# A change to a kernel

A Trainium2 kernel in raw Bass. Each change is traced through the code before it is run; then its result is given, and at the end why.

## The inputs

From the reference program:

~~~python
kernel_name = 'mk_prb_d2_jaxref_r8_d1cbe7'
~~~

The reference program's inputs, by name, type and shape:

~~~text
L0_attn_tokens: float32 [8, 512, 128]
L0_attn_wq: float32 [8, 128, 64]
L0_attn_wk: float32 [8, 128, 64]
L0_attn_wv: float32 [8, 128, 64]
L0_attn_wo: float32 [8, 64, 128]
L0_attn_w_lr: float32 [128, 2]
L0_attn_w_target: float32 [128, 128]
L0_attn_w_gates: float32 [128, 8]
L0_attn_rms_w: float32 [128]
L0_ffn_gate_w: float32 [16, 128]
L0_ffn_gate_bias: float32 [16]
L0_ffn_w1: float32 [16, 64, 128]
L0_ffn_w2: float32 [16, 128, 64]
L0_ffn_w3: float32 [16, 64, 128]
L0_ffn_ws1: float32 [64, 128]
L0_ffn_ws2: float32 [128, 64]
L0_ffn_ws3: float32 [64, 128]
L1_attn_Wq: float32 [128, 128]
L1_attn_Wk: float32 [128, 128]
L1_attn_Wv: float32 [128, 128]
L1_attn_Wo: float32 [128, 128]
L1_ffn_Wqkv: float32 [6, 128, 3072]
L1_ffn_q_scale: float32 [6, 64]
L1_ffn_k_scale: float32 [6, 64]
L1_ffn_Wo: float32 [6, 1024, 128]
L1_ffn_ln_g: float32 [6, 128]
L1_ffn_ln_b: float32 [6, 128]
L1_ffn_W1: float32 [6, 128, 682]
L1_ffn_b1: float32 [6, 682]
L1_ffn_W2: float32 [6, 341, 128]
L1_ffn_b2: float32 [6, 128]
~~~

## The kernel

This version passes the check below. Parts that the changes do not touch are left out, as marked.

~~~python
from contextlib import ExitStack
import numpy as np
import concourse.bass as bass
from concourse import mybir
F32 = mybir.dt.float32
BF16 = mybir.dt.bfloat16
ALU = mybir.AluOpType
ACT = mybir.ActivationFunctionType
AX = mybir.AxisListType
P = 128
D = 128
B, N = 8, 512
T = N // P
NEG = -1.0e30
BANKS, BANK = 8, 512
H0, E0 = 8, 64
PAIRS0 = H0 * E0 // P
EXPERTS, INTER, GROUPS, TOPK, TOPG = 16, 64, 4, 4, 2
CH0 = EXPERTS * INTER // P
H1, E1 = 16, 8
HG = 4
DEPTH, HL, EL, WIN = 6, 16, 64, 32
INNER = HL * EL
PAIRSL = INNER // P
DI = int(D * 4 * 2 / 3)
CW = [114, 114, 113]
QK_SCALE = 8.0
LN_EXP = "natural_log_exp_and_others"
TINY = 2.0 ** 24
LN_TINY_HALF = 12.0 * float(np.log(2.0))
class Steps:
    def __init__(self, sem, keys, past=()):
        self.sem, self.keys, self.past = sem, list(keys), set(past)
        self.at = {k: n + 1 for n, k in enumerate(self.keys)}
        self.n = len(self.keys)
        assert len(self.at) == self.n
        self.sent = 0
    def prime(self, eng, but=0):
        if self.n > but:
            eng.sem_inc(self.sem, self.n - but)
        self.sent = self.n - but
    def value(self, it, key):
        return (it + 1) * self.n + self.at[key]
    def before(self, it, key):
        return it * self.n + self.at[key]
    def wait(self, eng, it, key):
        if key not in self.past:
            eng.wait_ge(self.sem, self.value(it, key))
    def wait_before(self, eng, it, key):
        if key not in self.past:
            eng.wait_ge(self.sem, self.before(it, key))
    def done(self, ins, key):
        assert self.keys[self.sent % self.n] == key, (key, self.keys[self.sent % self.n])
        self.sent += 1
        ins.then_inc(self.sem, 1)
def settle(eng, passed):
    eng.sem_inc(passed, 1)
class Ring:
    def __init__(self, filled, slots, banks=BANKS):
        self.steps = Steps(filled, [key for key, _ in slots])
        self.banks = banks
        self.index = {key: n for n, (key, _) in enumerate(slots)}
        self.readers = [r for _, r in slots]
    def bank(self, key):
        return self.index[key] % self.banks
    def take(self, pe, it, key):
        n = self.index[key]
        if n >= self.banks:
            for steps, k in self.readers[n - self.banks]:
                steps.wait(pe, it, k)
        else:
            last = max(m for m in range(len(self.readers)) if m % self.banks == n % self.banks)
            for steps, k in self.readers[last]:
                steps.wait_before(pe, it, k)
        return self.bank(key)
    def freed(self, key):
        n = self.index[key]
        if n >= self.banks:
            return [(steps, steps.n + steps.at[k]) for steps, k in self.readers[n - self.banks] if k not in steps.past]
        last = max(m for m in range(len(self.readers)) if m % self.banks == n % self.banks)
        return [(steps, steps.at[k]) for steps, k in self.readers[last] if k not in steps.past]
    def take_both(self, pe, it, keys, also=()):
        latest = {}
        for steps, at in [*also, *(one for key in keys for one in self.freed(key))]:
            latest[steps] = max(at, latest.get(steps, at))
        for steps, at in latest.items():
            pe.wait_ge(steps.sem, it * steps.n + at)
        return [self.bank(key) for key in keys]
    def full(self, eng, it, key):
        self.steps.wait(eng, it, key)
        return self.bank(key)
class Chain:
    def __init__(self, eng, sem, n, once=False):
        self.eng, self.sem, self.n, self.sent, self.once = eng, sem, n, 0, once
    def link(self, it, ins):
        ins.then_inc(self.sem, 1)
        self.sent += 1
        self.eng.wait_ge(self.sem, self.sent if self.once else it * self.n + self.sent)
    def end(self):
        assert self.sent == self.n, self.sent
        self.sent = 0
PARITIES = 2
WK = 2 * WIN
MOVES = [6, 8, 8, 8]
def turn(t):
    return [("t", t, j) for j in range(4)]
def score(t):
    return [("sa", t)] + [("s", t, p) for p in range(PARITIES)]
def turn_probs(t):
    return [("pt", t, k) for k in range(2)]
def output(t):
    return [("oa", t)] + [("o", t, p) for p in range(PARITIES)]
def hidden_chunks():
    return [(a, c) for c in range(3) for a in ("gate", "up")]
def step(name):
    kind, *at = name.split(".")
    return (kind, *(int(n) for n in at))
BODY = [step(name) for name in """
# ... lines 119 to 127 left out
OF_LAST = (turn(3) + turn_probs(2) + score(3) + [("w", 3)] + output(2) + turn_probs(3) + output(3)
           + [("y",), ("xt",), ("xn",)] + hidden_chunks() + [("y2",)])
TRIPS = DEPTH * B
class Shared:
    def __init__(self, nc, ctx):
        def sb(name, shape, dt=F32):
            return ctx.enter_context(nc.sbuf_tensor(name, shape, dt))
# ... lines 135 to 141 left out
        self.passed = ctx.enter_context(nc.semaphore("passed"))
        self.state = sb("state", [P, B + 1, N + 1])
        self.psum = [ctx.enter_context(nc.psum_tensor(f"psum{b}", [P, BANK], F32)) for b in range(BANKS)]
def routing():
    return [("rt", k) for k in range(ROUTE)]
def expert_chunks(chunks):
    return [step for c in chunks for step in
            ([("h1", c), ("h3", c), ("g", c - 1)] if c else [("h1", c), ("h3", c)])]
def projections():
    return [(a, p) for p in range(PAIRS0) for a in "qk"] + [("v", t) for t in range(T)]
# ... lines 152 to 165 left out
def narrow_heads(r, scores):
    s = scores + [[]] * (T - 1 - len(scores))
    return (s[0] + [("bt", r, 0)] + s[1] + [("bt", r, 1), ("bp", r, 0)] + s[2]
            + [("bt", r, 2), ("bp", r, 1), ("bp", r, 2), ("bp", r, 3), ("oe", r)])
def scores_of(r):
    return [[("bs", r, i)] for i in reversed(range(1, T))]
def flat(parts):
    return [step for part in parts for step in part]
ROUTE = 13
# ... lines 175 to 177 left out
RANKS = 4
ACC = BANKS - 1
QUAD = 4
SPLIT = {**{n + 1: [("rt", n)] for n in range(ROUTE)}, 14: [("nx", 0)], 15: [("nx", 1)], 16: [("nx", 2)]}
EXPERT = ([("gs",), ("h1", 0), ("h3", 0), ("h1", 1), ("ag",), ("h3", 1), ("cq", 0), ("g", 0), ("ab",), ("h1", 2), ("h3", 2),
           ("g", 1), ("cq", 1)] + expert_chunks(range(3, CH0)) + [("h1", CH0), ("g", CH0 - 1), ("h3", CH0)]
          + [("xt",), ("tt",), ("y",)])
FIRST = [("nx", 0), ("nx", 1), ("nx", 2), ("xt",), ("tt",)]
HEAD = [("gr",)] + projections() + wide_heads(SPLIT) + EXPERT
NARROW_IN = [("x1t",), ("q1",), ("k1",), ("v1",)] + flat(scores_of(0)) + [("bn", 0)]
NARROW = (narrow_heads(0, scores_of(1)) + [("bn", 1)]
          + narrow_heads(1, scores_of(2)) + [("bo", 0), ("bn", 2)]
          + narrow_heads(2, scores_of(3)) + [("bo", 1), ("bn", 3)])
NARROW_OUT = [("bo", 3), ("ot",), ("y1",)]
LAST = [("ln",)] + NARROW_IN + NARROW + narrow_heads(3, []) + [("bo", 2)] + NARROW_OUT
PROJECTED = projections()
LOOP = ([("ln",)] + PROJECTED[:6] + [("gr",)] + PROJECTED[6:7] + [("x1t",)] + PROJECTED[7:9] + [("q1",), ("k1",)]
# ... lines 195 to 197 left out
class Buffers0:
    def __init__(self, nc, ctx):
        def sb(name, shape, dt=F32):
            return ctx.enter_context(nc.sbuf_tensor(name, shape, dt))
        GR = H0 + EXPERTS
# ... lines 203 to 241 left out
        self.const_loaded, self.const_made = (ctx.enter_context(nc.semaphore(n)) for n in ("const_loaded", "const_made"))
def pass0(nc, io, sh, ctx):
    buf = Buffers0(nc, ctx)
    for order, trips, first, name in ((FIRST, 1, 0, "n"), (HEAD, 1, 0, "h"), (LOOP, B - 1, 1, "m"), (LAST, 1, B, "l")):
        with ExitStack() as inner:
            mixed_layer(nc, io, sh, buf, inner, order, trips, first, name)
def mixed_layer(nc, io, sh, buf, ctx, order, trips, first, name):
# ... lines 249 to 264 left out
    GR = H0 + EXPERTS
    has = set(order)
    def sem(what):
        return ctx.enter_context(nc.semaphore(what + "_" + name))
    EVERY = set(FIRST) | set(LOOP)
    def steps(what, step_of):
        found = lambda keys: [x for x in map(step_of, keys) if x is not None]
        keys = found(order)
        return Steps(sem(what) if keys else None, keys, set(found(EVERY)) - set(keys))
    def named(**kinds):
        return lambda key: kinds.get(key[0])
    def placed(*kinds):
        return lambda key: key if key[0] in kinds else None
    def each(kind, n):
        keys = [(key[1:], x) for key in order if key[0] == kind for x in range(n)]
        past = {(key[1:], x) for key in EVERY if key[0] == kind for x in range(n)} - set(keys)
        return keys, past
    def counted(what, kind, n):
        keys, past = each(kind, n)
        return Steps(sem(what) if keys else None, keys, past)
# ... lines 285 to 311 left out
    link, rlink, passed = sem("link"), sem("rlink"), sh.passed
# ... lines 313 to 343 left out
    def chunk(c):
        return P if c < CH0 else INTER
    def unit(n):
        p, i = divmod(n, T)
        return p, i, (i + 1) * P
# ... lines 349 to 351 left out
    ALL_LOADED = 16 * (len(loads) + 7)
    ALL_MADE = 11
    opening = order is FIRST
    tokens = "s (t p) d -> p (s t) d"
    def each_trip(eng, body):
        if trips == 1:
            body(0, first)
        else:
            with eng.Fori(0, trips) as it:
                body(it, it + first)
    with nc.Block() as block:
        @block.sync
        def _(sp):
            if opening:
                sp.dma_start(xin[:, :, :], io["x"][0:1].rearrange(tokens, p=P)).then_inc(x_loaded, 16)
                for dst, what in loads:
                    sp.dma_start(dst[tuple(slice(None) for _ in dst.shape)], io[what]).then_inc(const_loaded, 16)
                sp.dma_start(wgr[:, 0:H0], io["wgates"]).then_inc(const_loaded, 16)
                sp.dma_start(wgr[:, H0:GR], io["wroute"]).then_inc(const_loaded, 16)
                sp.dma_start(gbias[:, :], io["gbias"].partition_broadcast(P)).then_inc(const_loaded, 16)
                sp.dma_start(tie16[:, :, :], io["tie16"].partition_broadcast(P)).then_inc(const_loaded, 16)
                sp.dma_start(tie4[:, :, :], io["tie4"].partition_broadcast(P)).then_inc(const_loaded, 16)
                sp.dma_start(w2[:, 0:CH0, :], io["w2"]).then_inc(const_loaded, 16)
                sp.dma_start(w2[0:INTER, CH0, :], io["ws2"]).then_inc(const_loaded, 16)
                return
            if ("y1",) in has:
                sp.sem_inc(stored, 16)
            def body(it, s):
                if ("y",) in has:
                    normed.wait_before(sp, it, "xn")
                    settle(sp, passed)
                    following = slice(1, 2) if trips == 1 else bass.ds((s + 1) % B, 1)
                    sp.dma_start(xin[:, :, :], io["x"][following].rearrange(tokens, p=P)).then_inc(x_loaded, 16)
                    moved.wait_before(sp, it, "x1")
                    settle(sp, passed)
                    own = slice(0, 1) if trips == 1 else bass.ds(s, 1)
                    sp.dma_start(xr[:, :, :], io["x"][own].rearrange(tokens, p=P)).then_inc(xr_loaded, 16)
                if ("y1",) in has:
                    moved.wait(sp, it, "sum")
                    settle(sp, passed)
                    done = slice(B - 1, B) if trips == 1 else bass.ds(s - 1, 1)
                    sp.dma_start(io["sums"][done].rearrange(tokens, p=P), sumout[:, :, :]).then_inc(stored, 16)
            each_trip(sp, body)
            if ("y1",) in has:
                sp.wait_ge(stored, 16 * trips + 16)
        @block.gpsimd
        def _(pool):
            if not opening:
                return
            for dst, value in ((eps5[:, :], 1e-5), (epst[:, :], float(np.finfo(np.float32).eps)),
                               (sh.lnt[:, :], LN_TINY_HALF), (v1a[:, :, :, :], 0.0), (nm[:, :, :, :], 0.0),
                               (gain[:, :, :, :], 0.0), (state[:, :, :], 0.0)):
                nc.gpsimd.memset(dst, value).then_inc(const_made, 1)
            pool.wait_ge(const_made, 7)
            nc.gpsimd.memset(v1a[:, :, :, E1:E1 + 1], 1.0).then_inc(const_made, 1)
            pool.wait_ge(const_loaded, ALL_LOADED)
            nc.gpsimd.tensor_copy(identb[:, :], ident[:, :]).then_inc(const_made, 1)
            nc.gpsimd.tensor_copy(maskc[:, :], buf.maskc_f[:, :]).then_inc(const_made, 1)
            nc.gpsimd.tensor_copy(sh.maskw[:, :, :], buf.maskw_f[:, :, :]).then_inc(const_made, 1)
        @block.tensor
        def _(pe):
# ... lines 413 to 417 left out
            def take(it, *keys, also=()):
                return [psum[b] for b in ring.take_both(pe, it, keys, also)]
            def turn4(it, key, src):
                ps, = take(it, key)
                for t in range(T):
                    last = nc.tensor.transpose(ps[:, t * P:(t + 1) * P], src(t), ident[:, :])
                ring.steps.done(last, key)
            def product(it, key, lhsT, rhs, m=P):
                ps, = take(it, key)
                ring.steps.done(nc.tensor.matmul(ps[0:m, :], lhsT, rhs, start=True, stop=True), key)
            def free_acc(it, out):
                if out in before_out:
                    evicted.wait(pe, it, before_out[out])
                else:
                    evicted.wait_before(pe, it, ("oc", PAIRS0 - 1))
# ... lines 433 to 634 left out
            def body(it, s):
                for key in order:
                    fill(it, key)
# ... lines 638 to 647 left out
            def full(it, key):
                return psum[ring.full(act, it, key)]
            def rsqrt(it, key, out, tmp, src, scale, eps):
                chain.link(it, nc.scalar.activation(tmp, src, ACT.Ln, bias=eps[:, 0:1], scale=scale))
                rooted.done(nc.scalar.activation(out, tmp, ACT.Exp, scale=-0.5), key)
# ... lines 653 to 727 left out
            def body(it, s):
                for key in order:
                    read(it, key)
                chain.end()
            each_trip(act, body)
        @block.vector
        def _(dve):
# ... lines 735 to 741 left out
            V = nc.vector
# ... lines 743 to 745 left out
            def full(it, key):
                return psum[ring.full(dve, it, key)]
            def moments(it, src, stats, mv, key):
                for t in range(T):
                    last = V.bn_stats(stats[:, t, :], src[:, t, :])
                chain.link(it, last)
                settle(dve, passed)
                for t in range(T):
                    last = V.bn_aggr(mv[:, t, :], stats[:, t, :])
                measured.done(last, key)
            def normalize(it, dst, src, mv, scale, key, root, norm):
                measured.wait(dve, it, key)
                rooted.wait(dve, it, root)
                for t in range(T):
                    last = V.tensor_scalar(dst[:, t, :], src[:, t, :], mv[:, t, 0:1], scale[:, t:t + 1],
                                           ALU.subtract, ALU.mult)
                normed.done(last, norm)
            def rank(it, values, gt, eq, tie, out, n):
                other = values.unsqueeze(2).to_broadcast([P, T, n, n])
                own = values.unsqueeze(3).to_broadcast([P, T, n, n])
                V.tensor_tensor(gt, other, own, ALU.is_gt)
                yield
                chain.link(it, V.tensor_tensor(eq, other, own, ALU.is_equal))
                yield
                chain.link(it, V.tensor_tensor(eq, eq, tie[:, :, :].unsqueeze(1).to_broadcast([P, T, n, n]), ALU.mult))
                yield
                chain.link(it, V.tensor_tensor(gt, gt, eq, ALU.add))
                yield
                chain.link(it, V.tensor_reduce(out[:, :, :], gt, AX.X, ALU.add))
# ... lines 775 to 797 left out
            def work(it, s, key):
# ... lines 799 to 824 left out
                elif kind == "rt":
                    if at[0] == 0:
                        moved.wait(dve, it, "sig")
                        settle(dve, passed)
                        pieces["route"] = route(it)
                    next(pieces["route"], None)
                elif kind == "as":
                    p, i, nk = unit(at[0])
# ... lines 833 to 838 left out
                elif kind == "gs":
# ... lines 840 to 842 left out
                    wide = [P, T, PAIRS0, H0]
                    moved.done(V.tensor_tensor(gain[:, :, :, 0:H0], rsum[:, :, :].unsqueeze(2).to_broadcast(wide),
                                               sig[:, :, 0:H0].unsqueeze(2).to_broadcast(wide), ALU.mult), "gain")
                elif kind == "ab":
                    for p in range(PAIRS0):
                        evicted.wait(dve, it, ("oc", p))
                        settle(dve, passed)
                        gained.done(V.tensor_tensor(oT[:, p, :], full(it, (*key, p))[:, :], oT[:, p, :], ALU.mult), (at, p))
                elif key == ("h3", CH0):
                    m = chunk(CH0)
                    silued.wait(dve, it, CH0)
                    settle(dve, passed)
                    gated.done(V.tensor_tensor(hT[0:m, CH0, :], full(it, key)[0:m, :], act1[0:m, CH0 % 2, :], ALU.mult), CH0)
                elif kind == "h3":
                    c = at[0]
                    silued.wait(dve, it, c)
                    settle(dve, passed)
                    multiplied.done(V.tensor_tensor(act1[:, c % 2, :], full(it, key)[:, :], act1[:, c % 2, :], ALU.mult), c)
                elif kind == "g":
                    c = at[0]
                    spread.wait(dve, it, ((c // QUAD,), c % QUAD))
                    multiplied.wait(dve, it, c)
                    settle(dve, passed)
                    gated.done(V.tensor_tensor(hT[:, c, :], hT[:, c, :], act1[:, c % 2, :], ALU.mult), c)
                elif kind == "y":
                    dve.wait_ge(xr_loaded, (it + 1) * 16)
# ... lines 869 to 876 left out
                elif kind == "k1":
                    ps = full(it, key)
                    for r in range(RANKS):
                        last = V.tensor_scalar(kz1[:, r, :], ps[:, :], hmk[:, r:r + 1], kone[:, r:r + 1], ALU.mult, ALU.add)
                    kspread.done(last, "k1")
                    copied.wait(dve, it, ("x1t",))
                    settle(dve, passed)
                    own = slice(B - 1, B) if trips == 1 else bass.ds(s - 1, 1)
                    V.tensor_copy(state[0:D // 2, own, 0:N].rearrange("p s n -> p (s n)"), x1T[0:D // 2, :])
                    V.tensor_copy(state[D // 2:D, own, 1:N + 1].rearrange("p s n -> p (s n)"), x1T[D // 2:D, :])
# ... lines 887 to 899 left out
                elif kind == "bo":
# ... lines 901 to 904 left out
                    normed_b.done(V.tensor_tensor(heads[:, :, :, r, :], src[:, :, :, 0:E1],
                                                  rec1[:, r, :, :].unsqueeze(3).to_broadcast([P, T, RANKS, E1]), ALU.mult), key)
                elif kind == "y1":
                    ps = full(it, key)
# ... lines 909 to 913 left out
            def body(it, s):
                for key in order:
                    work(it, s, key)
                chain.end()
            each_trip(dve, body)
def pass1(nc, io, sh, ctx):
    buf = Buffers(nc, ctx)
    transformer(nc, io, sh, buf, ctx, BODY)
    transformer(nc, io, sh, buf, ctx, OF_LAST)
class Buffers:
    def __init__(self, nc, ctx):
        def sb(name, shape, dt=F32):
            return ctx.enter_context(nc.sbuf_tensor(name, shape, dt))
# ... lines 927 to 929 left out
        self.lng, self.lnb, self.b2l = sb("lng", [P, 1]), sb("lnb", [P, 1]), sb("b2l", [P, 1])
        self.qks = sb("qks", [P, 2, DEPTH, EL])
        self.rot = sb("rot", [P, 4, T, EL])
        self.rots = sb("rots", [P, 4, T, EL])
        self.xw = sb("xw", [P, N + 1])
        self.xm = sb("xm", [P, N + 1])
# ... lines 936 to 939 left out
        self.cs = sb("cs", [P, 2, 4, 2, BANK])
        self.qk = sb("qk", [P, 4, BANK])
        self.qTl = sb("qTl", [P, 2, PAIRSL, P])
        self.kTl = sb("kTl", [P, PAIRSL, WIN + N])
# ... lines 944 to 954 left out
        self.qkv_loaded = [ctx.enter_context(nc.semaphore(f"qkv_loaded{j}")) for j in range(6)]
        self.o_loaded, self.ffn_loaded, self.rot_loaded, self.made = (
            ctx.enter_context(nc.semaphore(n)) for n in ("o_loaded", "ffn_loaded", "rot_loaded", "made"))
        self.vmoved = [ctx.enter_context(nc.semaphore(f"vmoved{t}")) for t in range(T)]
def transformer(nc, io, sh, buf, ctx, order):
    last_part = order is OF_LAST
    ident, identb, maskw, state, psum = sh.ident, sh.identb, sh.maskw, sh.state, sh.psum
    wqkv, wol, w1l, w2l, b1l, lng, lnb, b2l = buf.wqkv, buf.wol, buf.w1l, buf.w2l, buf.b1l, buf.lng, buf.lnb, buf.b2l
    qks, rot, rots, xw, xm, sq, ss, ssc = buf.qks, buf.rot, buf.rots, buf.xw, buf.xm, buf.sq, buf.ss, buf.ssc
    least = buf.least
    lns, rn, cs, qk, qTl, kTl, vl, vw = buf.lns, buf.rn, buf.cs, buf.qk, buf.qTl, buf.kTl, buf.vl, buf.vw
    negmaxl, probl, pT, suml, rs, oTl, stats = buf.negmaxl, buf.probl, buf.pT, buf.suml, buf.rs, buf.oTl, buf.stats
    mv, lnv, rstd, x2, x2T, gel, hf, qkv_loaded = buf.mv, buf.lnv, buf.rstd, buf.x2, buf.x2T, buf.gel, buf.hf, buf.qkv_loaded
    o_loaded, ffn_loaded, rot_loaded, made, vmoved = buf.o_loaded, buf.ffn_loaded, buf.rot_loaded, buf.made, buf.vmoved
    def sem(name):
        return ctx.enter_context(nc.semaphore(name + ("_tail" if last_part else "")))
    def steps(name, step_of):
        found = lambda keys: [x for x in map(step_of, keys) if x is not None]
        keys = found(order)
        return Steps(sem(name), keys, set(found(BODY)) - set(keys))
    def place(*kinds, only=lambda where: True):
        return lambda key: key[1:] if key[0] in kinds and only(key[1:]) else None
    def last_of(kind, step):
        return lambda key: step if key[0] == kind else None
    pieces = [(t, j) for t in range(T) for j in range(4)]
    fetched = steps("fetched", lambda key: "xw" if key == ("v", T - 1, 1) else None)
    scaled = sem("scaled")
    summed_rot = steps("summed_rot", place("qk"))
    rotated = Steps(sem("rotated"), [] if last_part else pieces, pieces if last_part else ())
    weighed = steps("weighed", place("s"))
    parts = steps("parts", place("qk"))
    summed = steps("summed", place("qk"))
    clamped = steps("clamped", lambda key: key[1] if key[0] == "n" else None)
    maxed = steps("maxedl", place("s"))
# ... lines 989 to 994 left out
    left = steps("left", last_of("y2", "state"))
    squared = steps("squared", place("qk"))
    vcopied = steps("vcopied", place("v"))
    rooted = steps("rootedl", lambda key: "ffn" if key[0] == "xt" else key[1] if key[0] == "n" else None)
# ... lines 999 to 1004 left out
    link, rlink, passed = sem("linkl"), sem("rlinkl"), sh.passed
    def readers(key):
        kind, at = key[0], key[1:]
        if kind == "qk":
            return [(squared, at)]
        if kind == "v":
# ... lines 1011 to 1031 left out
    def wait_made(steps, eng, it, key, before):
        (steps.wait_before if before else steps.wait)(eng, it, key)
    rest_at = lambda l, s: bass.ds((s + B - 1) % B + 1 - (l * B + s + TRIPS - 1) // TRIPS, 1)
    rest_loads = lambda l, s: (l * B + s + B - 1) // B + 1
    def values(t, w, p):
        if (w, p) in ((1, 0), (3, 1)):
            return vl[64 * p:64 * p + 64, t, p, :]
        return vw[64 * p:64 * p + 64, t % 2, {0: 0, 2: 1}.get(w, 2), :]
    with nc.Block() as block:
        @block.sync
        def _(sp):
            def load_output(layer):
                sp.dma_start(wol[:, :, :], io["wol"][layer].rearrange("l (c p) d -> p (l c) d", p=P)).then_inc(o_loaded, 16)
            def load_ffn(layer):
                sp.dma_start(w1l[:, :], io["w1l"][layer].rearrange("l p n -> p (l n)")).then_inc(ffn_loaded, 16)
                for dst, name in ((lng, "lng"), (lnb, "lnb"), (b2l, "b2l")):
                    sp.dma_start(dst[:, :], io[name][layer].rearrange("l p -> p l")).then_inc(ffn_loaded, 16)
                at = 0
                for c, m in enumerate(CW):
                    sp.dma_start(w2l[0:m, c, :], io["w2l"][layer][:, at:at + m, :].rearrange("l p d -> p (l d)")
                                 ).then_inc(ffn_loaded, 16)
                    for a in range(2):
                        sp.dma_start(b1l[0:m, a, c:c + 1], io["b1l"][layer][:, a * DI + at:a * DI + at + m]
                                     .rearrange("l p -> p l")).then_inc(ffn_loaded, 16)
                    at += m
            def load_qkv(layer, j):
                cols = slice(j * BANK, (j + 1) * BANK)
                sp.dma_start(wqkv[:, cols], io["wqkv"][layer][:, :, cols].rearrange("l p n -> p (l n)")
                             ).then_inc(qkv_loaded[j], 16)
# ... lines 1061 to 1075 left out
            for t in range(T):
                sp.sem_inc(vmoved[t], 16 * MOVES[t])
            sp.dma_start(rot[:, :, :, :], io["rot"]).then_inc(rot_loaded, 16)
            for a, name in enumerate(("qs", "ks")):
                sp.dma_start(qks[:, a, :, :], io[name].partition_broadcast(P)).then_inc(rot_loaded, 16)
            load_output(slice(0, 1))
            load_ffn(slice(0, 1))
            for j in range(6):
                load_qkv(slice(0, 1), j)
            sp.wait_ge(made, 10)
            with sp.Fori(0, DEPTH) as l:
                it = l * B
                one = bass.ds(l, 1)
                move_values(it, 0)
                move_values(it, 1)
                ring.steps.wait(sp, it, ("y",))
                settle(sp, passed)
                load_output(one)
                move_values(it, 2)
                move_values(it, 3)
                left.wait(sp, it, "state")
                settle(sp, passed)
                load_ffn(one)
                with sp.Fori(1, B - 1) as s:
                    for t in range(T):
                        move_values(it + s, t)
                for t in range(T - 1):
                    move_values(it + B - 1, t)
                for j, key in enumerate([("qk", T - 1, j) for j in range(4)] + [("v", T - 1, j) for j in range(2)]):
                    ring.steps.wait(sp, it + B - 1, key)
                    settle(sp, passed)
                    load_qkv(bass.ds((l + 1) % DEPTH, 1), j)
                move_values(it + B - 1, T - 1)
            for j in range(6):
                sp.wait_ge(qkv_loaded[j], DEPTH * 16 + 16)
        FFN_LOADS = 4 + 3 * 3
        @block.gpsimd
        def _(pool):
            for s in (summed_rot, rotated, weighed):
                s.prime(pool)
            pool.sem_inc(scaled, 4)
            def work(it, s, key):
                kind, at = key[0], key[1:]
                if kind == "qk":
                    t, j = at
                    parts.wait(pool, it, at)
                    halves = lambda a: a.rearrange("p (h two c) -> p h two c", two=2, c=EL // 2)
                    own = halves(cs[:, t % 2, j, 0, :])
                    summed_rot.done(nc.gpsimd.tensor_tensor(own, own, halves(cs[:, t % 2, j, 1, :])[:, :, ::-1, :],
                                                            ALU.add), at)
                elif kind == "n":
                    t = at[0]
                    rooted.wait(pool, it, t)
                    for j in range(4):
                        ring.steps.wait(pool, it, ("t", (t - 1) % T, j))
                        summed_rot.wait(pool, it, (t, j))
                        rotated.done(nc.gpsimd.tensor_tensor(
                            qk[:, j, :].rearrange("p (h c) -> p h c", c=EL),
                            cs[:, t % 2, j, 0, :].rearrange("p (h c) -> p h c", c=EL),
                            rn[:, t % 2, 8 * j:8 * j + 8].unsqueeze(2).to_broadcast([P, 8, EL]), ALU.mult), (t, j))
                elif key == ("v", T - 1, 1):
                    left.wait_before(pool, it, "state")
                    ring.steps.wait(pool, it, key)
                    settle(pool, passed)
                    fetched.done(nc.gpsimd.tensor_copy(
                        xw[:, :], state[:, bass.ds((s + 1) % B, 1), :].rearrange("p s n -> p (s n)")), "xw")
                elif kind == "w":
                    t = at[0]
                    inverted.wait(pool, it, t)
                    for k in range(2):
                        p = probl[:, t % 2, 4 * k:4 * k + 4, :, :].rearrange("p c two k -> p (c two) k")
                        r = rs[:, t % 2, 4 * k:4 * k + 4, :].rearrange("p c two -> p (c two)")
                        weighed.done(nc.gpsimd.tensor_tensor(p, p, r.unsqueeze(2).to_broadcast([P, 8, WK]), ALU.mult), (t, k))
            if last_part:
                for key in order:
                    work(0, 0, key)
                return
            for dst in (qTl[:, :, :, :], xm[:, :], qk[:, :, :], kTl[:, :, :], probl[:, :, :, :, :], vl[:, :, :, :],
                        vw[:, :, :, :], pT[:, :, :], oTl[:, :, :]):
                nc.gpsimd.memset(dst, 0.0).then_inc(made, 1)
            nc.gpsimd.memset(least[:, :], 1e-24).then_inc(made, 1)
            nc.gpsimd.tensor_copy(xw[:, :], state[:, 0, :]).then_inc(fetched.sem, 1)
            pool.wait_ge(rot_loaded, 48)
            with pool.Fori(0, DEPTH) as l:
                parts.wait_before(pool, l * B, pieces[-1])
                for a in range(2):
                    for b in (2 * a, 2 * a + 1):
                        nc.gpsimd.tensor_tensor(
                            rots[:, b, :, :], rot[:, b, :, :],
                            qks[:, a, bass.ds(l, 1), :].to_broadcast([P, T, EL]), ALU.mult).then_inc(scaled, 1)
                for s in range(B):
                    it = l * B + s
                    for key in order:
                        work(it, s, key)
        @block.tensor
        def _(pe):
            ring.steps.prime(pe)
            pe.wait_ge(made, 10)
            def score_half(t, banks, pairs):
                last = [None, None]
                for c in pairs:
                    for w in range(4):
                        for p in range(PARITIES):
                            rows = slice(64 * p, 64 * p + 64)
                            last[p] = nc.tensor.matmul(
                                banks[p][WIN * w:WIN * w + WIN, c * WK:(c + 1) * WK],
                                qTl[rows, t % 2, c, WIN * w:WIN * w + WIN],
                                kTl[rows, c, t * P + WIN * w:t * P + WIN * w + WK],
                                start=False, stop=True, skip_group_check=True)
                return last
            def output_half(t, banks, blocks):
                last = [None, None]
                for k in blocks:
                    for w in range(4):
                        for half in range(2):
                            for p in range(PARITIES):
                                c = 2 * k + half
                                rows = slice(64 * p, 64 * p + 64)
                                last[p] = nc.tensor.matmul(
                                    banks[p][64 * half:64 * half + 64, k * P + WIN * w:k * P + WIN * w + WIN],
                                    values(t, w, p)[:, c * EL:(c + 1) * EL], pT[rows, c, WIN * w:WIN * w + WIN],
                                    start=True, stop=True, skip_group_check=True)
                return last
            def fill(it, l, s, key):
                kind, at = key[0], key[1:]
                if kind in ("n", "w") or kind in ("s", "o") and at[1] == 1:
                    return
                t = at[0] if at else 0
                if kind == "sa":
                    turned_k = (tcopied, tcopied.n + tcopied.at[t, 3])
                    banks = [psum[b] for b in ring.take_both(pe, it, [("s", t, p) for p in range(PARITIES)], [turned_k])]
                    mask = sh.maskw[:, min(t, 1), :].unsqueeze(1).to_broadcast([P, PAIRSL, WK])
                    for p in range(PARITIES):
                        nc.tensor.matmul(banks[p][:, :].rearrange("p (c k) -> p c k", k=WK), identb[:, :], mask,
# ... lines 1210 to 1226 left out
                if kind == "o":
# ... lines 1228 to 1232 left out
                    return
                if key == ("qk", 0, 0):
                    fetched.wait_before(pe, it, "xw")
                ps = psum[ring.take(pe, it, key)]
                if kind in ("qk", "v"):
                    if t == 0:
                        settle(pe, passed)
# ... lines 1240 to 1243 left out
                elif kind == "t":
                    wait_made(rotated, pe, it, at, t == T - 1)
                    for c in range(4):
                        last = nc.tensor.transpose(ps[:, c * P:(c + 1) * P], qk[:, at[1], c * P:(c + 1) * P], ident[:, :])
                elif kind == "pt":
                    k = at[1]
# ... lines 1250 to 1279 left out
            if last_part:
                for key in order:
                    fill(0, DEPTH, 0, key)
                return
            with pe.Fori(0, DEPTH) as l:
                for s in range(B):
                    it = l * B + s
# ... lines 1287 to 1289 left out
        def _(act):
# ... lines 1291 to 1295 left out
            def read(it, l, s, key):
                kind, at = key[0], key[1:]
                t = at[0] if at else 0
                if kind in ("up", "y2", "y", "w", "sa", "oa"):
                    return
                if kind == "n":
                    clamped.wait(act, it, t)
                    chain.link(it, nc.scalar.activation(lns[:, :], ssc[:, t % 2, :], ACT.Ln, scale=TINY))
                    rooted.done(nc.scalar.activation(rn[:, t % 2, :], lns[:, :], ACT.Exp, scale=-0.5,
                                                     bias=sh.lnt[:, 0:1]), t)
                    return
                if kind == "s":
                    centered.wait(act, it, at)
                    x = probl[:, t % 2, :, at[1], :]
                    exped.done(nc.scalar.activation(x, x, ACT.Exp), at)
                    return
                ps = psum[ring.full(act, it, key)]
                if kind == "qk":
                    parts.wait(act, it, at)
                    n = 4 * t + at[1]
                    if n >= 2:
                        summed.wait(act, it, pieces[n - 2])
                    else:
                        summed.wait_before(act, it, pieces[n - 2])
                    squared.done(nc.scalar.activation(sq[:, n % 2, :], ps[:, :], ACT.Square), at)
                elif kind == "v":
                    vcopied.done(nc.scalar.copy(vl[:, t, at[1], :], ps[:, :]), at)
                elif kind == "xn":
                    act.wait_ge(ffn_loaded, rest_loads(l, s) * (16 * FFN_LOADS))
                    settle(act, passed)
                    affine.done(nc.scalar.activation(x2T[:, :], ps[:, :], ACT.Identity, scale=lng[:, 0:1],
                                                     bias=lnb[:, 0:1]), "x2T")
                elif kind == "t":
                    src = ps[:, :].rearrange("p (c n) -> p c n", n=P)
                    if at[1] < 2:
                        last = nc.scalar.copy(qTl[:, t % 2, 4 * at[1]:4 * at[1] + 4, :], src)
                    else:
                        last = nc.scalar.copy(kTl[:, 4 * at[1] - 8:4 * at[1] - 4, WIN + t * P:WIN + (t + 1) * P], src)
                    tcopied.done(last, at)
                elif kind == "pt":
                    turned.done(nc.scalar.copy(pT[:, 4 * at[1]:4 * at[1] + 4, :], ps[:, :].rearrange("p (h n) -> p h n", n=P)), at)
                elif kind == "o":
                    ocopied.done(nc.scalar.copy(oTl[:, 4 * at[1]:4 * at[1] + 4, t * P:(t + 1) * P],
                                                ps[:, :].rearrange("p (c n) -> p c n", n=P)), at)
                elif kind == "xt":
                    ffn.wait(act, it, "var")
                    chain.link(it, nc.scalar.activation(lnv[:, :], mv[:, :, 1], ACT.Ln, bias=sh.eps5[:, 0:1]))
                    rooted.done(nc.scalar.activation(rstd[:, :], lnv[:, :], ACT.Exp, scale=-0.5), "ffn")
                elif kind == "gate":
                    if t == 0:
                        act.wait_ge(ffn_loaded, rest_loads(l, s) * (16 * FFN_LOADS))
                    if t == 2:
                        hidden.wait(act, it, 0)
                    m = CW[t]
                    gelued.done(nc.scalar.activation(gel[0:m, t % 2, :], ps[0:m, :], ACT.Gelu, bias=b1l[0:m, 1, t:t + 1]), t)
                    if t == 2:
                        nc.scalar.preload_act_table_set(LN_EXP)
            if last_part:
                for key in order:
                    read(0, DEPTH, 0, key)
                chain.end()
                return
            with act.Fori(0, DEPTH) as l:
                for s in range(B):
                    it = l * B + s
                    for key in order:
                        read(it, l, s, key)
                    chain.end()
        @block.vector
        def _(dve):
            for s in (parts, summed, clamped, maxed, centered, totalled, inverted, mid, ffn, hidden, left):
                s.prime(dve)
            dve.wait_ge(made, 10)
            V = nc.vector
            chain = Chain(dve, link, LINKS1)
            HALF = D // 2
            def unshift(ins_of, it_rows=((0, HALF, 0), (HALF, D, 1))):
                for a, b, d in it_rows:
                    last = ins_of(a, b, d)
                return last
            def sum_squares(it, piece):
                squared.wait(dve, it, piece)
                j = piece[1]
                summed.done(V.tensor_reduce(ss[:, piece[0] % 2, 8 * j:8 * j + 8], sq[:, j % 2, :].rearrange("p (h c) -> p h c", c=EL),
                                            AX.X, ALU.add), piece)
            def center(it, t, p):
                maxed.wait(dve, it, (t, p))
                centered.done(V.tensor_tensor(
                    probl[:, t % 2, :, p, :], psum[ring.bank(("s", t, p))][:, :].rearrange("p (c k) -> p c k", k=WK),
                    negmaxl[:, t % 2, :, p].unsqueeze(2).to_broadcast([P, PAIRSL, WK]), ALU.add), (t, p))
            def total(it, t, p):
                exped.wait(dve, it, (t, p))
                totalled.done(V.tensor_reduce(suml[:, t % 2, :, p], probl[:, t % 2, :, p, :], AX.X, ALU.add), (t, p))
            def read(it, l, s, key):
                kind, at = key[0], key[1:]
                t = at[0] if at else 0
                if kind == "n":
                    sum_squares(it, (t, 3))
                    summed.wait(dve, it, (t, 3))
                    clamped.done(V.tensor_tensor(ssc[:, t % 2, :], ss[:, t % 2, :], least[:, :].to_broadcast([P, 2 * HL]), ALU.max), t)
                if kind == "w":
                    for p in range(PARITIES):
                        total(it, t, p)
                    totalled.wait(dve, it, (t, 1))
                    inverted.done(V.reciprocal(rs[:, t % 2, :, :], suml[:, t % 2, :, :]), t)
                if kind in ("n", "w", "sa", "oa", "v", "t", "pt", "o", "xn", "gate"):
                    return
                ps = psum[ring.full(dve, it, key)]
                if kind == "qk":
                    j = at[1]
                    if t >= 2:
                        rotated.wait(dve, it, (t - 2, j))
                    else:
                        rotated.wait_before(dve, it, (t + 2, j))
                    table = 2 * (j // 2)
                    twice = ps[:, :].unsqueeze(1).to_broadcast([P, 2, BANK]).rearrange("p i (h c) -> p i h c", c=EL)
                    by_head = rots[:, table:table + 2, t, :].unsqueeze(2).to_broadcast([P, 2, 8, EL])
                    parts.done(V.tensor_tensor(cs[:, t % 2, j, :, :].rearrange("p i (h c) -> p i h c", c=EL),
                                               twice, by_head, ALU.mult), at)
                    if j:
                        sum_squares(it, (t, j - 1))
# ... lines 1417 to 1425 left out
                        ALU.add)), "xm")
                elif kind == "xt":
                    for c in range(T):
                        last = V.bn_stats(stats[:, c, :], ps[:, c * P:(c + 1) * P])
                    chain.link(it, last)
                    settle(dve, passed)
                    for c in range(T):
                        last = V.bn_aggr(mv[:, c, :], stats[:, c, :])
                    ffn.done(last, "var")
                    ffn.wait(dve, it, "var")
                    rooted.wait(dve, it, "ffn")
                    for c in range(T):
                        last = V.tensor_scalar(x2[:, c, :], ps[:, c * P:(c + 1) * P], mv[:, c, 0:1], rstd[:, c:c + 1],
                                               ALU.subtract, ALU.mult)
                    ffn.done(last, "x2")
                elif kind == "up":
                    m = CW[t]
                    gelued.wait(dve, it, t)
                    hidden.done(V.scalar_tensor_tensor(out=hf[0:m, t, :], in0=ps[0:m, :], scalar=b1l[0:m, 0, t:t + 1],
                                                       in1=gel[0:m, t % 2, :], op0=ALU.add, op1=ALU.mult), t)
                else:
                    last = unshift(lambda a, b, d: V.scalar_tensor_tensor(
                        out=state[a:b, rest_at(l, s), d:N + d].rearrange("p s n -> p (s n)"), in0=ps[a:b, :],
                        scalar=b2l[a:b, 0:1], in1=xm[a:b, d:N + d], op0=ALU.add, op1=ALU.add))
                    left.done(last, "state")
            if last_part:
                for key in order:
                    read(0, DEPTH, 0, key)
                chain.end()
                return
            with dve.Fori(0, DEPTH) as l:
                for s in range(B):
                    it = l * B + s
                    dve.wait_ge(scaled, l * 4 + 8)
                    for key in order:
                        read(it, l, s, key)
                    chain.end()
def pass2(nc, io, sh, ctx):
    ident, state, psum = sh.ident, sh.state, sh.psum
    def sb(name, shape, dt=F32):
        return ctx.enter_context(nc.sbuf_tensor(name, shape, dt))
    def sem(name):
        return ctx.enter_context(nc.semaphore(name))
    xf, sums, out = sb("xf", [P, N]), sb("sums_in", [P, T, D]), sb("outs", [P, T, D])
    straight, turned, added, loaded, stored = (sem(n) for n in ("straight", "turned", "added", "loaded", "stored2"))
    passed = sh.passed
    tokens = "s (t p) d -> p (s t) d"
    with nc.Block() as block:
        @block.sync
        def _(sp):
            sp.sem_inc(stored, 16)
            with sp.Fori(0, B) as s:
                sp.wait_ge(added, s + 1)
                settle(sp, passed)
                sp.dma_start(sums[:, :, :], io["sums"][bass.ds(s, 1)].rearrange(tokens, p=P)).then_inc(loaded, 16)
                sp.wait_ge(added, s + 2)
                settle(sp, passed)
                sp.dma_start(io["out"][bass.ds(s, 1)].rearrange(tokens, p=P), out[:, :, :]).then_inc(stored, 16)
            sp.wait_ge(stored, 16 * B + 16)
        @block.scalar
        def _(act):
            with act.Fori(0, B) as s:
                act.wait_ge(turned, s + 1)
                one = bass.ds(s, 1)
                nc.scalar.copy(xf[0:D // 2, :], state[0:D // 2, one, 0:N].rearrange("p s n -> p (s n)"))
                nc.scalar.copy(xf[D // 2:D, :], state[D // 2:D, one, 1:N + 1].rearrange("p s n -> p (s n)")
                               ).then_inc(straight, 1)
        @block.tensor
        def _(pe):
            pe.sem_inc(turned, 1)
            with pe.Fori(0, B) as s:
                pe.wait_ge(straight, s + 1)
                pe.wait_ge(added, s + 1)
                for t in range(T):
                    last = nc.tensor.transpose(psum[0][:, t * P:(t + 1) * P], xf[:, t * P:(t + 1) * P], ident[:, :])
                last.then_inc(turned, 1)
        @block.vector
        def _(dve):
            dve.sem_inc(added, 1)
            with dve.Fori(0, B) as s:
                dve.wait_ge(turned, s + 2)
                dve.wait_ge(loaded, s * 16 + 16)
                dve.wait_ge(stored, s * 16 + 16)
                nc.vector.tensor_tensor(out[:, :, :], psum[0][:, :].rearrange("p (t d) -> p t d", t=T), sums[:, :, :],
                                        ALU.add).then_inc(added, 1)
LINKS0 = {"n": 1, "h": 18, "m": 23, "l": 5}
LINKS1 = 1
def build(nc, io):
    with ExitStack() as ctx:
        sh = Shared(nc, ctx)
        with ExitStack() as inner:
            pass0(nc, io, sh, inner)
        with ExitStack() as inner:
            pass1(nc, io, sh, inner)
        with ExitStack() as inner:
            pass2(nc, io, sh, inner)
def rotary():
    f = np.float32
    half = np.arange(0, EL, 2, dtype=f)
    inv_freq = (f(1.0) / f(10000.0) ** (half / f(EL))).astype(f)
    tok = np.arange(N, dtype=f)
    freqs = tok[:, None] * inv_freq[None, :]
    freqs = np.concatenate([freqs, freqs], -1).astype(np.float64)
    base = ((half + f(0.4 * EL)) / f(1.4 * EL)).astype(np.float64)
    power = (tok - N // 2) / (WIN // 2)
    scale = base[None, :] ** power[:, None].astype(np.float64)
    scale = np.concatenate([scale, scale], -1)
    cos, sin = np.cos(freqs), np.sin(freqs)
    sin[:, :EL // 2] *= -1
    of_source = lambda a: np.concatenate([a[:, EL // 2:], a[:, :EL // 2]], -1)
    tables = np.stack([QK_SCALE * cos * scale, of_source(QK_SCALE * sin * scale), cos / scale, of_source(sin / scale)])
    return np.ascontiguousarray(tables.reshape(4, T, P, EL).transpose(2, 0, 1, 3).astype(f))
def masks():
    q, k = np.arange(P)[:, None], np.arange(P)[None, :]
    causal = np.where(k <= q, 0.0, NEG)
    r, own = np.arange(WK)[None, :], q % WIN
    later = np.where((own <= r) & (r <= own + WIN), 0.0, NEG)
    first = np.where((q < WIN) & (r < WIN), NEG, later)
    return causal.astype(np.float32), np.stack([first, later], 1).astype(np.float32)
def kernel(**inputs):
# ... lines 1546 to 1560 left out
    up = lambda w, shared: np.concatenate([w.reshape(EXPERTS * INTER, D), shared], 0).T
    by_parity = lambda w: w.reshape(DEPTH, D, PAIRSL, PARITIES, EL).transpose(0, 1, 3, 2, 4).reshape(DEPTH, D, INNER)
    wqkv = a["L1_ffn_Wqkv"]
    wqkv = np.concatenate([wqkv[:, :, :2 * INNER], by_parity(wqkv[:, :, 2 * INNER:])], -1)
    wol = a["L1_ffn_Wo"].reshape(DEPTH, PAIRSL // 2, 2, PARITIES, EL, D).transpose(0, 3, 1, 2, 4, 5).reshape(DEPTH, INNER, D)
    arrays = {
        "ident": np.eye(P, dtype=f), "maskc": causal, "maskw": window, "sel": pick,
        "tie16": earlier(EXPERTS), "tie4": earlier(GROUPS), "rot": rotary(),
        "x": a["L0_attn_tokens"],
        "wq0": flat(a["L0_attn_wq"]), "wk0": flat(a["L0_attn_wk"]), "wv0": flat(a["L0_attn_wv"]),
# ... lines 1571 to 1584 left out
    io = {k[3:]: nc.dram_tensor(k, v.shape, mybir.dt.from_np(v.dtype), kind="ExternalInput").ap()
          for k, v in arrays.items()}
    io["out"] = nc.dram_tensor("out", (B, N, D), F32, kind="ExternalOutput").ap()
    io["sums"] = nc.dram_tensor("sums", (B, N, D), F32, kind="Internal").ap()
# ... lines 1589 to 1592 left out
~~~

## The check

Each version is built for the chip and then run in the instruction-level simulator with its race detector on. The run must end, and the outputs must be finite and agree with the reference within bounds. A version can fail by a data race, a semaphore race, a deadlock, NaN or inf, wrong values, a read of memory that it has not written, or a refusal by the build. The simulator fills memory that was never written with NaN and refuses most reads of bytes that still belong to an earlier tile. The race detector takes semaphore waits and drains, with what follows from them, as order. Queue order serves between TensorE's matmuls and transposes, except in the row-tile case below; on another engine it does not order a compute instruction's write after an earlier compute instruction's read, whatever the distance. It also counts as data races, when nothing orders them, two engines on one PSUM bank and 32-partition quadrant, reads included; two matmuls from different row tiles of one tiling mode into one bank and quadrant; and two Pool instructions in which different Q7 cores both read or both write the same 16 partitions, the cores being counted from each operand's start partition. A wait on an engine's compute instruction covers its earlier compute instructions. Most reads of SBUF or PSUM bytes last written under another tensor's name are refused, padding included.

## Change 1, to the kernel above

~~~diff
--- before.py
+++ after.py
@@ -1113,7 +1113,6 @@
         def _(pool):
             for s in (summed_rot, rotated, weighed):
                 s.prime(pool)
-            pool.sem_inc(scaled, 4)
             def work(it, s, key):
                 kind, at = key[0], key[1:]
                 if kind == "qk":
@@ -1155,14 +1154,7 @@
                 nc.gpsimd.memset(dst, 0.0).then_inc(made, 1)
             nc.gpsimd.memset(least[:, :], 1e-24).then_inc(made, 1)
             nc.gpsimd.tensor_copy(xw[:, :], state[:, 0, :]).then_inc(fetched.sem, 1)
-            pool.wait_ge(rot_loaded, 48)
             with pool.Fori(0, DEPTH) as l:
-                parts.wait_before(pool, l * B, pieces[-1])
-                for a in range(2):
-                    for b in (2 * a, 2 * a + 1):
-                        nc.gpsimd.tensor_tensor(
-                            rots[:, b, :, :], rot[:, b, :, :],
-                            qks[:, a, bass.ds(l, 1), :].to_broadcast([P, T, EL]), ALU.mult).then_inc(scaled, 1)
                 for s in range(B):
                     it = l * B + s
                     for key in order:
@@ -1378,6 +1370,11 @@
                 j = piece[1]
                 summed.done(V.tensor_reduce(ss[:, piece[0] % 2, 8 * j:8 * j + 8], sq[:, j % 2, :].rearrange("p (h c) -> p h c", c=EL),
                                             AX.X, ALU.add), piece)
+            def scale_tables(l):
+                for a in range(2):
+                    for b in (2 * a, 2 * a + 1):
+                        V.tensor_tensor(rots[:, b, :, :], rot[:, b, :, :], qks[:, a, bass.ds(l, 1), :].to_broadcast([P, T, EL]),
+                                        ALU.mult).then_inc(scaled, 1)
             def center(it, t, p):
                 maxed.wait(dve, it, (t, p))
                 centered.done(V.tensor_tensor(
@@ -1453,12 +1450,18 @@
                     read(0, DEPTH, 0, key)
                 chain.end()
                 return
+            dve.wait_ge(rot_loaded, 48)
+            scale_tables(0)
             with dve.Fori(0, DEPTH) as l:
                 for s in range(B):
                     it = l * B + s
-                    dve.wait_ge(scaled, l * 4 + 8)
+                    dve.wait_ge(scaled, l * 4 + 4)
                     for key in order:
                         read(it, l, s, key)
+                        if s == B - 1 and key == pieces[-1]:
+                            parts.wait(dve, it, key)
+                            settle(dve, passed)
+                            scale_tables((l + 1) % DEPTH)
                     chain.end()
 def pass2(nc, io, sh, ctx):
     ident, state, psum = sh.ident, sh.state, sh.psum
~~~

### Trace

1. The diff, hunk by hunk.
   - Hunk 1 drops `pool.sem_inc(scaled, 4)`, the Pool's prime of `scaled`.
   - Hunk 2 drops Pool's `pool.wait_ge(rot_loaded, 48)`. It also drops, per layer, `parts.wait_before(pool, l * B, pieces[-1])` and the four `tensor_tensor` into `rots`, each raising `scaled` by 1.
   - Hunk 3 adds `scale_tables(l)` on Vector: four `V.tensor_tensor` from `rot` and `qks` into `rots`, each `.then_inc(scaled, 1)`.
   - Hunk 4 adds `dve.wait_ge(rot_loaded, 48)` and `scale_tables(0)` before the loop. It lowers the wait from `l * 4 + 8` to `l * 4 + 4`, and adds a guarded refresh inside the key loop: `if s == B - 1 and key == pieces[-1]:`.

2. Hunk 1, the count. Before, the value on entering layer l was 4 (prime) + 4 for each of layers 0 to l, so 8 at l=0, 12 at l=1 and 28 at l=5. That matches `l * 4 + 8`. Now there is no prime. The intended value is 4 from `scale_tables(0)` plus 4 from each refresh, so 4, 8, 12 and so on, matching `l * 4 + 4` if a refresh really happens once in each layer. The constants agree with each other; the refresh itself has to be checked in step 6.

3. Hunk 2, the removed waits. Does anything left on Pool need `rot_loaded`? The printed Pool work reads `cs`, `rn`, `probl`, `rs` and `state`, none loaded by those three DMAs. The readers of `rot` and `qks` are now only in `scale_tables`, behind `dve.wait_ge(rot_loaded, 48)`. The producers are one DMA for `rot` and two for `qks`, 16 each, 48 in all. Waiting on the full sum of all three is sound, since only the full count shows that every load has landed.

   Did `parts.wait_before(pool, l * B, pieces[-1])` protect anything else? It held Pool's overwrite of `rots` until Vector's last `parts` product of the layer before. Pool no longer writes `rots`, and each Pool "qk" step still takes `parts.wait(pool, it, at)` before touching `cs`. Its removal leaves no Pool access bare.

4. Hunk 3, operands. `rots[:, b, :, :]` is [128, 4, 64] in SBUF, and so is `rot[:, b, :, :]`. `qks[:, a, bass.ds(l, 1), :]` is [128, 1, 64] broadcast to [128, 4, 64]. All are fp32 and start at partition 0, so both inputs lie in the same quadrant. The Trainium skill's Vector engine page ties its hang to two SBUF inputs starting in different quadrants, which does not occur here. With l = 0 the argument is a plain integer; `bass.ds((s + 1) % B, 1)` in Pool work is also called with Python integers, since s comes from `range(B)`. The operands are legal.

5. Layer 0, first trip. `scale_tables(0)` issues four writes, taking `scaled` from 0 to 4. At l=0, s=0, `dve.wait_ge(scaled, 4)` is met when all four complete, so the same-engine read of `rots` through `by_head` is ordered by a semaphore. For s=1 to 7 the same bound of 4 is already met. No earlier read of `rots` exists to conflict with these writes. All of layer 0 can proceed as far as the changed lines go.

6. Hunk 4, the guard. Does `key == pieces[-1]` ever hold? `pieces = [(t, j) for t in range(T) for j in range(4)]` with T = 512 // 128 = 4, so `pieces[-1]` is `(3, 3)`, two integers.

   The loop is `for key in order:` with `order` being `BODY`, and `BODY = [step(name) for name in ...`. The function `step` returns `(kind, *(int(n) for n in at))`, so the last projection step is `("qk", 3, 3)`. `read` confirms the form with `kind, at = key[0], key[1:]`, and `parts` is keyed by `at` through `place("qk")`.

   The names in the string are left out, yet every element has a string first: `kind` comes from `name.split(".")` and is never converted. A tuple starting with a string never equals `(3, 3)`. The comparison is Python at build time, and it is false for every key, including those at s = 7.

7. What follows from step 6. The lines `parts.wait(dve, it, key)`, `settle(dve, passed)` and `scale_tables((l + 1) % DEPTH)` are never emitted. The missing emission raises no build error, because no count is asserted on `scaled`: it is a bare semaphore from `sem("scaled")`, not a `Steps`. The only increments on it are the four of `scale_tables(0)`, which sit before `dve.Fori` and run once.

8. The loop by hand. At l=0 the wait is 4 and the value is 4, so it passes. At l=1, s=0 the wait is `1 * 4 + 4` = 8 and the value is 4. No other printed line raises this semaphore: Pool's prime and Pool's products are both gone. Vector stops there. Middle and last layers, wanting 16 at l=3 and 24 at l=5, are never reached.

   The others then stall. Pool's `parts.wait(pool, 8, (0, 0))` needs Vector's next product. ScalarE's "qk" step likewise takes `parts.wait(act, it, at)`. SP needs `left.wait(sp, it, "state")` for it=8, which Vector would give.

9. Remaining places. The tail call with `OF_LAST` returns before `dve.wait_ge(rot_loaded, 48)` and has no "qk" key; its `scaled` semaphore is simply unused. Could stale `rots` give wrong values first? The wrong tables would be read only from layer 1 on, beyond the blocked wait. Could an unordered refresh race with layer 0 reads? The refresh does not exist, so no second write to `rots` happens.

10. Weighing. Layer 0's changed accesses are ordered, and the operands are legal. The guard compares a three-part key with a two-part piece, so the per-layer refresh is never built, and Vector waits for 8 on a semaphore that ends at 4. This holds on every schedule, at the start of the second layer. The forecast is a hang.

Verdict before the run: it deadlocks (chance of passing: 2 in 100).

### Result

The version deadlocked.

~~~text
DeadlockException: Deadlock detected!
simulate(): machine quiescent with 6 timeline(s) still parked — deadlock:
  The program has branches, so an instruction said to be still to come may never run.
  Core 0: DVE is stuck at I-21286 (FusedRegOps, just before kernel.py:1410): scaled (Sem195) is 4 and must be >= 8. Everything found on this core that adds to it has run; DVE I-17994 (TensorTensor, kernel.py:1376) is the last in program order.
  Core 0: PL is stuck at I-5788 (TensorTensor, kernel.py:1123): parts (Sem199) is 144 and must be >= 145. DVE I-18019 (TensorTensor, kernel.py:1410) adds 1 on each pass of its loop, and DVE is stuck in that loop at I-21286; 127 more instructions would add to it.
  Core 0: ACT is stuck at I-21222 (FusedRegOps, just before kernel.py:1312): parts (Sem199) is 144 and must be >= 145. DVE I-18019 (TensorTensor, kernel.py:1410) adds 1 on each pass of its loop, and DVE is stuck in that loop at I-21286; 127 more instructions would add to it.
  Core 0: SP is stuck at I-5416 (EventSemaphore, just before kernel.py:1070): vcopied (Sem211) is 72 and must be >= 74. ACT I-14779 (TensorCopy, kernel.py:1314) adds 1 on each pass of its loop, and ACT is stuck in that loop at I-21222; 63 more instructions would add to it.
  Core 0: PE is stuck at I-7406 (EventSemaphore, just before kernel.py:1244): squared (Sem210) is 144 and must be >= 145. ACT I-14709 (Activation, kernel.py:1312) adds 1 on each pass of its loop, and ACT is stuck in that loop at I-21222; 127 more instructions would add to it.
~~~

## Trying a fix

Steps 6 to 8 found it: the false guard leaves `scaled` at 4 where DVE, entering layer 1, must see 8. The guard needs the `"qk"` kind in front. The hidden `parts.wait(dve, it, key)` has the same slip: `parts` is keyed by the bare piece.

~~~diff
--- before.py
+++ after.py
@@ -1459,6 +1459,6 @@
                     for key in order:
                         read(it, l, s, key)
-                        if s == B - 1 and key == pieces[-1]:
-                            parts.wait(dve, it, key)
+                        if s == B - 1 and key == ("qk", *pieces[-1]):
+                            parts.wait(dve, it, pieces[-1])
                             settle(dve, passed)
                             scale_tables((l + 1) % DEPTH)
~~~

The guard now holds once per layer, so `scaled` goes 4, 8, 12 and meets `l * 4 + 4`; the last refresh leaves a harmless 28. The wait on `parts` orders the earlier reads of `rots` before the new writes. The new risk is an ordering with Pool that the old `scaled` wait supplied at layer starts, but within a layer the other waits already carry it. A pass is likely. Chance of passing: 90 in 100.

The patched version passed the check.

The pass confirms that the repaired guard builds the refresh and that `scaled` then meets every layer's wait; the patched version was not run on a chip. The patch cures the fault and gives up no part of the change. The corrected argument of `parts.wait` and the guard ran together, so neither is proven alone, though `parts` is keyed by pairs in the code. The printed lines show no other place to mend.

## Why change 1 failed

The deciding rule is in the code: a Python condition inside an unrolled key loop is evaluated at build time, and one that is never true emits no instruction. Before the change no guard stood there: Pool primed `scaled` and rebuilt `rots` once in each layer, after `parts.wait_before(pool, l * B, pieces[-1])`. A chip would hang too (not run), since a wait whose increments do not exist cannot be met; the Trainium skill's page on debugging hangs lists unsatisfiable semaphore waits as a cause.

The trace in hindsight. Step 6 decided it, by comparing the tuples; steps 7 and 8 drew the right count from it. Step 8 misplaces SP's stall: SP does have `left.wait(sp, it, "state")` ahead of it for it=8, but it parks earlier, on `vcopied`, 72 against 74, an increment of ScalarE's, likely in the layer's first `move_values`, whose body is left out. The other numbers recount correctly: 8, 12 and 28 before the change; 4, 8, 16 and 24 after; 48 for the loads. The run settles step 5's doubt whether layer 0 gets through: 144 on `parts` is 16 primed and 8 * 16 products. Step 6 rested on `step`, not on the hidden list. Its words "the last projection step" are loose, since the "v" steps are filled by the same projection branch; the comparison of the tuples is not affected. Step 7 quoted `parts.wait(dve, it, key)` without noting that a full key is not among the pairs that `parts` is keyed by.

To carry over. When work moves under a build-time guard inside an unrolled key loop, write out both sides of the comparison as values: a guard that never matches emits nothing, and the later waits count on increments that do not exist.
